# A change to a kernel

A Trainium2 kernel in raw Bass. Each change is traced through the code before it is run; then its result is given, and at the end why.

## The inputs

From the reference program:

~~~python
kernel_name = 'mk_hybrid_d2_jaxref_r8_d91d5f'
~~~

The reference program's inputs, by name, type and shape:

~~~text
L0_attn_a_x: float32 [32, 256, 128]
L0_attn_a_Wq: float32 [128, 128]
L0_attn_a_bq: float32 [128]
L0_attn_a_Wk: float32 [128, 128]
L0_attn_a_bk: float32 [128]
L0_attn_a_Wv: float32 [128, 128]
L0_attn_a_bv: float32 [128]
L0_attn_a_rel_emb: float32 [16, 511]
L0_attn_b_qkv_w: float32 [384, 128]
L0_attn_b_qkv_b: float32 [384]
L0_attn_b_out_w: float32 [128, 128]
L0_attn_b_out_b: float32 [128]
L0_ffn_Wg: float32 [8, 128]
L0_ffn_ln_scale: float32 [8, 128]
L0_ffn_ln_bias: float32 [8, 128]
L0_ffn_W1: float32 [8, 128, 32]
L0_ffn_b1: float32 [8, 32]
L0_ffn_W2: float32 [8, 32, 128]
L0_ffn_b2: float32 [8, 128]
L1_attn_a_Wq: float32 [128, 128]
L1_attn_a_bq: float32 [128]
L1_attn_a_Wk: float32 [128, 128]
L1_attn_a_bk: float32 [128]
L1_attn_a_Wv: float32 [128, 128]
L1_attn_a_bv: float32 [128]
L1_attn_a_Wo: float32 [128, 128]
L1_attn_a_bo: float32 [128]
L1_attn_a_rel_emb: float32 [257, 8]
L1_attn_b_w_qkv: float32 [3072, 128]
L1_attn_b_w_out: float32 [128, 1024]
L1_ffn_w_shared_in: float32 [128, 256]
L1_ffn_w_shared_out: float32 [128, 128]
L1_ffn_w1_shared: float32 [128, 256]
L1_ffn_w2: float32 [8, 128, 128]
L1_ffn_w_gate: float32 [128, 8]
L1_ffn_gate_bias: float32 [8]
~~~

## The kernel

This version passes the check below. Parts that the changes do not touch are left out, as marked.

~~~python
import numpy as np
import concourse.bass as bass
from concourse import mybir
from contextlib import ExitStack
F32 = mybir.dt.float32
BF16 = mybir.dt.bfloat16
ALU = mybir.AluOpType
ACT = mybir.ActivationFunctionType
AX = mybir.AxisListType
P = 128
D = 128
SEQ = 256
TPB = SEQ // P
NH = 16
DH = D // NH
# ... lines 16 to 23 left out
BIG = 3.0e38
def chain(engine, sem, base):
    done = [0]
    def step(instruction):
        done[0] += 1
        instruction.then_inc(sem, 1)
    def settle(but=0):
        engine.wait_ge(sem, base + (done[0] - but))
    return step, settle, lambda: done[0]
def core(nc, ctx, n_batches):
    tiles = TPB * n_batches
    sb = lambda name, shape: ctx.enter_context(nc.sbuf_tensor(name, shape, F32))
    return {
        "nc": nc, "batches": n_batches, "tiles": tiles,
        "x": sb("x_stream", [P, tiles + PAD, D]),
        "moments": sb("moments", [P, tiles + PAD, 2]),
# ... lines 40 to 43 left out
        "psum": ctx.enter_context(nc.psum_tensor("banks", [P, 8, 512], F32)),
    }
def load_steps(c, ctx, x_dram, ident_dram):
# ... lines 47 to 49 left out
    sem = nc.alloc_semaphore
    x_loaded = [sem(f"x_loaded{k}") for k in range(n_chunks)]
    ident_loaded, zeroed, stats_done, moments_done = sem("ident_loaded"), sem("zeroed"), sem("l_stats"), sem("l_mom")
    stats = ctx.enter_context(nc.sbuf_tensor("l_stats_sb", [P, 8, 6], F32))
# ... lines 54 to 60 left out
        nc.vector.memset(c["moments"][:, c["tiles"]:, :], 0.0).then_inc(zeroed, 1)
# ... lines 62 to 86 left out
def rstd_steps(c, tag, double):
    nc = c["nc"]
    chain_sem, root_in, root_out = (nc.alloc_semaphore(tag + n) for n in ("r_chain", "r_in", "r_out"))
# ... lines 90 to 94 left out
    def take_rstd(dve):
        step, settle, steps = chain(dve, chain_sem, 0)
# ... lines 97 to 107 left out
        nc.vector.tensor_scalar(shifted, c["moments"][:, :, 1], LN_EPS, None, ALU.add).then_inc(root_in, 1)
# ... lines 109 to 113 left out
            step(nc.vector.tensor_tensor(shifted, shifted, c["moments"][:, :, 1], ALU.mult))
# ... lines 115 to 121 left out
def store_stage(c, out_dram):
    nc = c["nc"]
    with nc.cleanup_on_exit(), ExitStack() as ctx:
        stored = nc.alloc_semaphore("stored")
# ... lines 126 to 134 left out
def later(n, by=1):
    return not isinstance(n, int) or n >= by
def each_pair(engine, count, unit):
    for u in range(2):
        unit(u, u)
    with engine.Fori(1, count // 2) as pair:
        for u in range(2):
            unit(pair * 2 + u, u)
def normalise(engine, c, xh, n, scale, tiles=TPB):
    for t in range(tiles):
        tile = bass.ds(n * tiles + t, 1)
        ins = engine.tensor_scalar(xh[:, t, :], c["x"][:, tile, :].rearrange("p a d -> p (a d)"),
                                      c["moments"][:, tile, 0], scale[:, tile], ALU.subtract, ALU.mult)
    return ins
def normalise_by_pool(pool, nc, c, xh, n, scale, centred, tiles=TPB):
    here = bass.ds(n * tiles, tiles)
# ... lines 151 to 154 left out
MEASURE_STEPS = 2
def updater(c, ctx, tag, tiles=TPB):
    nc = c["nc"]
    sb = lambda name, shape: ctx.enter_context(nc.sbuf_tensor(tag + name, shape, F32))
    fresh, stats, fresh_moments = sb("fresh", [P, tiles, D]), sb("stats", [P, tiles, 6]), sb("fresh_moments", [P, tiles, 2])
    summed, added, measured = (nc.alloc_semaphore(tag + n) for n in ("summed", "added", "measured"))
    def add(n, delta):
        nc.vector.tensor_tensor(fresh[:, :, :], c["x"][:, bass.ds(n * tiles, tiles), :], delta, ALU.add).then_inc(summed, 1)
    def measure(dve, n, step, settle, part):
        if part == 0:
            for t in range(tiles):
                ins = nc.vector.bn_stats(stats[:, t, :], fresh[:, t, :])
            step(ins)
        elif part == 1:
            settle()
            nc.vector.tensor_scalar(c["x"][:, bass.ds(n * tiles, tiles), :], fresh[:, :, :], 0.0, None, ALU.add).then_inc(added, 1)
            for t in range(tiles):
                ins = nc.vector.bn_aggr(fresh_moments[:, t, :], stats[:, t, :])
            step(ins)
        else:
            settle()
            nc.vector.tensor_scalar(c["moments"][:, bass.ds(n * tiles, tiles), :], fresh_moments[:, :, :], 0.0, None,
                                    ALU.add).then_inc(measured, 1)
            dve.wait_ge(measured, n + 1)
    def close(dve, n, step, settle, delta):
        add(n, delta)
        dve.wait_ge(summed, n + 1)
        for part in range(3):
            measure(dve, n, step, settle, part)
    return fresh, summed, added, add, measure, close
def attention_bias_stage(c, w, x_dram, ident_dram):
    nc = c["nc"]
    scale = -1.0 / float(np.sqrt(DH))
    DEPTH = 4
    with nc.cleanup_on_exit(), ExitStack() as ctx:
        sb = lambda name, shape, dt=F32: ctx.enter_context(nc.sbuf_tensor("a_" + name, shape, dt))
        sem = lambda n: nc.alloc_semaphore("a_" + n)
# ... lines 192 to 208 left out
        fresh, summed, added, add, measure, close = updater(c, ctx, "a_")
# ... lines 210 to 213 left out
        weights, bias_in, preset, cleared, bias_neg, bq_ready = (
            sem(n) for n in ("weights", "bias_in", "preset", "cleared", "bias_neg", "bq_ready"))
        xh_done, xt_ps, xt_sb, qk_ps, v_ps, qk_sb, v_sb, parts_done, pool_chain = (
            sem(n) for n in ("xh_done", "xt_ps", "xt_sb", "qk_ps", "v_ps", "qk_sb", "v_sb", "parts_done", "pool_chain"))
        s_ready, m_done, e_done, t_done, ce_done, co_done, av_done, o_done, f_ps, f_done, dve_chain = (
# ... lines 219 to 248 left out
        def _(pool):
# ... lines 250 to 254 left out
            def split(n, u):
# ... lines 256 to 258 left out
                step, settle, steps = chain(pool, pool_chain, n * 2)
# ... lines 260 to 270 left out
        def _(act):
# ... lines 272 to 274 left out
            def copy_xt(n, u):
                act.wait_ge(xt_ps, n + 1)
                if later(n, 2):
                    act.wait_ge(v_ps, n - 1)
                nc.scalar.activation(xt[:, u], ps_xt, ACT.Copy).then_inc(xt_sb, 1)
# ... lines 280 to 333 left out
        def _(dve):
            take_moments(dve)
            take_rstd(dve)
            def norm(n):
                if later(n):
                    dve.wait_ge(xt_ps, n)
                normalise(nc.vector, c, xh, n, c["rstd"]).then_inc(xh_done, 1)
# ... lines 341 to 348 left out
            def maxima(n, s):
# ... lines 350 to 354 left out
                for qt in range(TPB):
                    ins = nc.vector.tensor_tensor_reduce(
                        out=sc[:, at, qt, :], in0=ps_s[:, s % 2, qt * SEQ:(qt + 1) * SEQ], in1=bias[:, s, qt, :],
                        scale=1.0, scalar=BIG, op0=ALU.add, op1=ALU.min, accum_out=nmax[:, at, qt:qt + 1])
# ... lines 359 to 376 left out
            def batch(n, u):
                step, settle, steps = chain(dve, dve_chain, (n - 1) * 3)
# ... lines 379 to 408 left out
            last = c["batches"] - 1
            step, settle, steps = chain(dve, dve_chain, last * 3)
# ... lines 411 to 413 left out
        def _(pe):
# ... lines 415 to 430 left out
            def project_v(n, u):
                if later(n):
                    pe.wait_ge(v_sb, n)
                    pe.wait_ge(xt_sb, n + 2)
# ... lines 435 to 471 left out
            def transpose_out(n):
                pe.wait_ge(o_done, NG * (n + 1))
                pe.wait_ge(xt_sb, n + 3)
# ... lines 475 to 498 left out
            pe.wait_ge(weights, 16 * 5)
# ... lines 500 to 507 left out
            last = c["batches"] - 1
            values(last, last % 2, NG - 1)
            transpose_out(last)
CH = 64
NC = NH * CH // P
NPIECE = 12
def causal_attention_stage(c, w):
    nc = c["nc"]
    scale = -1.0 / float(np.sqrt(CH))
    DEPTH = 4
    with nc.cleanup_on_exit(), ExitStack() as ctx:
        sb = lambda name, shape, dt=F32: ctx.enter_context(nc.sbuf_tensor("c_" + name, shape, dt))
        sem = lambda n: nc.alloc_semaphore("c_" + n)
# ... lines 521 to 531 left out
        fresh, summed, added, add, measure, close = updater(c, ctx, "c_")
# ... lines 533 to 536 left out
        weights, dve_chain = (sem(n) for n in ("weights", "dve_chain"))
        xh_done, xt_ps, xt_sb, piece_ps, act_pieces, dve_pieces = (
            sem(n) for n in ("xh_done", "xt_ps", "xt_sb", "piece_ps", "act_pieces", "dve_pieces"))
        passed, passed_pool, s_ready, m_done, e_done, inverted, n_done, t_done, ce_done, co_done, av_done, o_done, y_ps = (
            sem(n) for n in ("passed", "passed_pool", "s_ready", "m_done", "e_done", "inverted", "n_done", "t_done", "ce_done",
                             "co_done", "av_done", "o_done", "y_ps"))
        n_weights = 16 * 5
        HALF = NPIECE // 2
# ... lines 545 to 548 left out
        def _(sp):
            for dst, src in ((wq, "wq"), (wk, "wk"), (wv, "wv"), (mask, "mask")):
                sp.dma_start(dst[:, :], w[src]).then_inc(weights, 16)
            sp.dma_start(wo[:, :, :], w["wo"]).then_inc(weights, 16)
        @block.gpsimd
        def _(pool):
            def divide(n, s):
                at = s % DEPTH
                pool.wait_ge(inverted, n * NH + s + 1)
                pool.sem_inc(passed_pool, 1)
# ... lines 559 to 566 left out
        def copy_piece(copy, n, u, i):
# ... lines 568 to 573 left out
            t, half = divmod(i - 8, 2)
            return copy(v[:, u, t, half * 512:(half + 1) * 512], bank)
        @block.scalar
        def _(act):
            take_roots(act)
            def copy_xt(n):
                act.wait_ge(xt_ps, n + 1)
                if later(n):
                    act.wait_ge(piece_ps, NPIECE * n)
                nc.scalar.activation(xt[:, :], ps_xt, ACT.Copy).then_inc(xt_sb, 1)
            def piece(n, u, i):
# ... lines 585 to 589 left out
                copy_piece(lambda out, in_: nc.scalar.activation(out, in_, ACT.Copy), n, u, i).then_inc(act_pieces, 1)
            def exps(n, s):
# ... lines 592 to 595 left out
                for t, span in SPAN:
                    ins = nc.scalar.activation(prob[:, at, span], sc[:, at, span], ACT.Exp, bias=nmax[:, at, t:t + 1],
                                               scale=-1.0, accum_out=total[:, at, t:t + 1])
                ins.then_inc(e_done, 1)
            def copy_pt(n, s):
# ... lines 601 to 603 left out
                nc.scalar.activation(pt[:, s % 4, :], ps_t[:, s % 2, 0:P + SEQ], ACT.Copy).then_inc(co_done, 1)
            def copy_out(n, pr):
# ... lines 606 to 608 left out
                nc.scalar.activation(ot[:, pr, :], ps_o[:, pr % 2, 0:SEQ], ACT.Copy).then_inc(o_done, 1)
# ... lines 610 to 631 left out
        def _(dve):
            take_rstd(dve)
            def norm(n):
                if later(n):
                    dve.wait_ge(xt_ps, n)
                normalise(nc.vector, c, xh, n, c["rstd"]).then_inc(xh_done, 1)
# ... lines 638 to 644 left out
            def maxima(n, s):
# ... lines 646 to 649 left out
                dve.sem_inc(passed, 1)
                for t, span in SPAN:
                    in1 = mask[:, P:SEQ] if t == 0 else mask[:, :]
                    ins = nc.vector.tensor_tensor_reduce(
                        out=sc[:, at, span], in0=ps_s[:, s % 2, span], in1=in1, scale=1.0, scalar=BIG, op0=ALU.add,
# ... lines 655 to 670 left out
            norm(0)
            for i in range(1, NPIECE, 2):
                piece(0, 0, i)
            norm(1)
            dve.wait_ge(weights, n_weights)
# ... lines 676 to 679 left out
            def batch(n, u):
                step, settle, steps = chain(dve, dve_chain, (n - 1) * 2)
                for pr in range(NC):
# ... lines 683 to 692 left out
                    if pr in (2, 3, 4) and later(n):
                        dve.wait_ge(summed, n)
                        measure(dve, n - 1, step, settle, pr - 2)
                    if pr == 6:
                        norm(n + 2)
                    invert(*following[1])
            each_pair(dve, c["batches"], batch)
            last = c["batches"] - 1
            step, settle, steps = chain(dve, dve_chain, last * 2)
            add_result(last)
            dve.wait_ge(summed, last + 1)
            for part in range(3):
                measure(dve, last, step, settle, part)
        @block.tensor
        def _(pe):
            def transpose_x(n):
                pe.wait_ge(xh_done, n + 1)
                if later(n):
                    pe.wait_ge(dve_pieces, HALF * n)
                for t in range(TPB):
                    ins = nc.tensor.transpose(ps_xt[:, t * P:(t + 1) * P], xh[:, t, :], c["ident"][:, :])
                ins.then_inc(xt_ps, 1)
            def piece(n, i):
                if i == 0:
                    pe.wait_ge(xt_sb, n + 1)
                elif i >= 2:
                    pe.wait_ge(dve_pieces if i % 2 else act_pieces, HALF * n + i // 2)
# ... lines 720 to 725 left out
                else:
                    t, half = divmod(i - 8, 2)
                    ins = nc.tensor.matmul(bank, xt[:, t * P:(t + 1) * P], wv[:, half * 512:(half + 1) * 512], start=True, stop=True)
                ins.then_inc(piece_ps, 1)
            def scores(n, u, pr):
                if pr == 0:
                    pe.wait_ge(act_pieces, HALF * n + 4)
                    pe.wait_ge(dve_pieces, HALF * n + 4)
                if pr or later(n):
                    pe.wait_ge(m_done, n * NH + 2 * pr)
                for t, span in reversed(SPAN):
                    for j in range(2):
                        rows = slice(j * CH, (j + 1) * CH)
# ... lines 739 to 748 left out
            def values(n, u, ch):
                pe.wait_ge(ce_done, n * NC + ch + 1)
                pe.wait_ge(co_done, n * NC + ch + 1)
                if ch == 0:
                    pe.wait_ge(act_pieces, HALF * (n + 1))
                    pe.wait_ge(dve_pieces, HALF * (n + 1))
                if ch >= 2 or later(n):
                    pe.wait_ge(o_done, n * NC + ch - 1)
                if ch == 1 and later(n):
                    pe.wait_ge(summed, n)
                for t in range(TPB):
                    for j in range(2):
                        head = 2 * ch + j
                        queries = slice(0, SEQ) if t == 0 else slice(P, SEQ)
                        weights_t = pt[:, head % 4, 0:SEQ] if t == 0 else pt[:, head % 4, SEQ:SEQ + P]
                        ins = nc.tensor.matmul(ps_o[j * CH:(j + 1) * CH, ch % 2, queries], v[:, u, t, head * CH:(head + 1) * CH],
                                               weights_t, start=t == 0, stop=t == TPB - 1, tile_position=(0, j * CH))
                ins.then_inc(av_done, 1)
            def project_out(n):
                pe.wait_ge(o_done, NC * (n + 1))
                for t in range(TPB):
                    for ch in range(NC):
                        ins = nc.tensor.matmul(ps_y[:, t * P:(t + 1) * P], ot[:, ch, t * P:(t + 1) * P], wo[:, ch, :],
                                               start=ch == 0, stop=ch == NC - 1)
                ins.then_inc(y_ps, 1)
            pe.wait_ge(weights, n_weights)
            transpose_x(0)
            for i in range(NPIECE):
                piece(0, i)
            scores(0, 0, 0)
            scores(0, 0, 1)
            def batch(n, u):
                for pr in range(NC):
                    for j in range(2):
                        transpose_p(n, 2 * pr + j)
                    if pr == 0:
                        transpose_x(n + 1)
                    for i in AT_PAIR[pr]:
                        piece(n + 1, i)
                    if pr == 0 and later(n):
                        project_out(n - 1)
                    scores(n, u, pr + 2) if pr + 2 < NC else scores(n + 1, 1 - u, pr + 2 - NC)
                    values(n, u, pr)
            each_pair(pe, c["batches"], batch)
            last = c["batches"] - 1
            project_out(last)
def gated_expert_stage(c, w, tag, out_dram=None):
    nc = c["nc"]
# ... lines 797 to 802 stand in the diff
        w_in = sb("w_in", [P, 2, 2, H])
        w_so, w2, wg = sb("w_so", [P, D]), sb("w2", [P, NE, D]), sb("wg", [P, NE])
        gbias, order = sb("gbias", [P, BT, NE]), sb("order", [P, BT, NE])
        xh, xt = sb("xh", [P, BT, D]), sb("xt", [P, 2, BTOK])
        gate = sb("gate", [P, 2, BTOK])
        hid = sb("hid", [P, 2, 2, BTOK])
# ... lines 809 to 822 stand in the diff
        block = ctx.enter_context(nc.Block())
        @block.sync
        def _(sp):
            for dst, src in ((w_in, "in"), (w_so, "shared_out"), (w2, "w2"), (wg, "gate"), (gbias, "gbias"), (order, "order")):
                sp.dma_start(dst[tuple(slice(None) for _ in dst.shape)], w[src]).then_inc(weights, 16)
            if out_dram is not None:
                dst = out_dram.rearrange("b (t p) d -> p (b t) d", p=P)
                def store(n, u):
                    here = bass.ds(n * BT, BT)
                    sp.wait_ge(added, n + 1)
                    sp.dma_start(dst[:, here, :], c["x"][:, here, :]).then_inc(stored, 16)
                each_pair(sp, blocks, store)
                sp.wait_ge(stored, 16 * blocks)
        @block.tensor
        def _(pe):
            def transpose_x(n):
                pe.wait_ge(xh_done, n + 1)
                if later(n):
                    pe.wait_ge(logit_sb, n)
                for t in range(BT):
                    ins = nc.tensor.transpose(ps_xt[:, t * P:(t + 1) * P], xh[:, t, :], c["ident"][:, :])
                ins.then_inc(xt_ps, 1)
            def logits(n, u):
                pe.wait_ge(xt_sb, n + 1)
                for t in range(BT):
                    ins = nc.tensor.matmul(ps_logit[:, t, :], xt[:, u, t * P:(t + 1) * P], wg[:, :], start=True, stop=True)
                ins.then_inc(logit_ps, 1)
            def hidden(n, u, k):
                if k or later(n):
                    pe.wait_ge(hid_done, n * 2 + k)
                for ab in range(2):
                    ins = nc.tensor.matmul(ps_ab[:, ab], w_in[:, k, ab, :], xt[:, u], start=True, stop=True)
                ins.then_inc(ab_ps, 1)
# ... lines 856 to 875 stand in the diff
            transpose_x(0)
            logits(0, 0)
            hidden(0, 0, 0)
            transpose_x(1)
# ... lines 880 to 892 stand in the diff
        def _(pool):
            def norm(n):
# ... lines 895 to 904 stand in the diff
            def copy_xt(n, u):
                act.wait_ge(xt_ps, n + 1)
# ... lines 907 to 912 stand in the diff
                    act.wait_ge(hid_done, n * 2 + k - 1)
                nc.scalar.activation(gate[:, k, :], ps_ab[:, 0], ACT.Silu).then_inc(gate_sb, 1)
# ... lines 915 to 928 stand in the diff
            dve.sem_inc(rstd_done, 1)
            wide = lambda t: t.rearrange("p (a o) -> p a o", o=1).broadcast_to([P, BT, NE])
            def multiply(n, u, k):
                dve.wait_ge(gate_sb, n * 2 + k + 1)
                if later(n, 2):
                    dve.wait_ge(r_ps if k else so_ps, n * 4 - 4 if k else n - 1)
                nc.vector.tensor_tensor(hid[:, u, k, :], gate[:, k, :], ps_ab[:, 1], ALU.mult).then_inc(hid_done, 1)
            def gate_front(n, g_step, g_settle):
                dve.wait_ge(logit_ps, n + 1)
                nc.vector.tensor_tensor(logit[:, :, :], ps_logit, gbias[:, :, :], ALU.add).then_inc(logit_sb, 1)
                dve.wait_ge(logit_sb, n + 1)
                g_step(nc.vector.tensor_reduce(peak[:, :], logit[:, :, :], AX.X, ALU.max))
                g_settle()
                nc.vector.tensor_tensor(logit[:, :, :], logit[:, :, :], wide(peak[:, :]), ALU.subtract).then_inc(exp_in, 1)
            def gate_back(n, u, i, g_step, g_settle):
                if i == 0:
                    dve.wait_ge(exp_out, n + 1)
                    g_step(nc.vector.tensor_reduce(total[:, :], prob[:, :, :], AX.X, ALU.add))
                    return
                g_settle()
                if i == 1:
                    g_step(nc.vector.reciprocal(total[:, :], total[:, :]))
                elif i == 2:
                    g_step(nc.vector.tensor_tensor(prob[:, :, :], prob[:, :, :], wide(total[:, :]), ALU.mult))
                elif i < 8:
                    g_step(pick_step(nc, i - 3, pick1[:, :, :], prob[:, :, :], order[:, :, :], peak[:, :], cand[:, :, :]))
                elif i == 8:
                    g_step(nc.vector.scalar_tensor_tensor(left[:, :, :], pick1[:, :, :], -2.0, prob[:, :, :], ALU.mult, ALU.add))
                elif i < 14:
                    g_step(pick_step(nc, i - 9, pick2[:, :, :], left[:, :, :], order[:, :, :], peak[:, :], cand[:, :, :]))
# ... lines 959 to 988 stand in the diff
            multiply(0, 0, 0)
# ... lines 990 to 1010 stand in the diff
EH = 32
NHALF = NE * EH // P
def pick_step(nc, i, picked, values, order, peak, cand):
    wide = lambda t: t.rearrange("p (a o) -> p a o", o=1).broadcast_to([P, BT, NE])
    if i == 0:
        return nc.vector.tensor_reduce(peak, values, AX.X, ALU.max)
    if i == 1:
        return nc.vector.tensor_tensor(cand, values, wide(peak), ALU.is_equal)
    if i == 2:
        return nc.vector.tensor_tensor(cand, cand, order, ALU.mult)
    if i == 3:
        return nc.vector.tensor_reduce(peak, cand, AX.X, ALU.max)
    return nc.vector.tensor_tensor(picked, cand, wide(peak), ALU.is_equal)
def expert_stage(c, w, tag):
    nc = c["nc"]
    blocks = c["tiles"] // BT
    with nc.cleanup_on_exit(), ExitStack() as ctx:
        sb = lambda name, shape, dt=F32: ctx.enter_context(nc.sbuf_tensor(tag + name, shape, dt))
        sem = lambda n: nc.alloc_semaphore(tag + n)
        w1, w1s, b1 = sb("w1", [P, NE, EH]), sb("w1s", [P, NE, EH]), sb("b1", [P, NHALF])
        lns, lnb, wg = (sb(n, [P, NE]) for n in ("lns", "lnb", "wg"))
        own = sb("own", [P, NHALF, NE])
        foldsum = sb("foldsum", [P, NHALF])
        folded = sb("folded", [P, NHALF, NE])
        w2, b2 = sb("w2", [P, NHALF, D]), sb("b2", [NE, D])
        spread32, spread = sb("spread32", [NE, NHALF, P]), sb("spread", [NE, NHALF, P], BF16)
        order = sb("order", [P, BT, NE])
        xh, xt = sb("xh", [P, BT, D]), sb("xt", [P, 2, BTOK])
        hid, masked = (sb(n, [P, 2, NHALF, BTOK]) for n in ("hid", "masked"))
        peak, cand, picked = sb("peak", [P, BT]), sb("cand", [P, BT, NE]), sb("picked", [P, BT, NE])
        pick32, pick16 = sb("pick32", [NE, 2, BTOK]), sb("pick16", [NE, 2, BTOK], BF16)
        fresh, summed, added, add, measure, close = updater(c, ctx, tag, BT)
        ps_xt, ps_h, ps_small, ps_pick, ps_mask, ps_y = (
            c["psum"][:, 0], c["psum"][:, 1:3], c["psum"][:, 3], c["psum"][:, 4], c["psum"][:, 5:7], c["psum"][:, 7])
        ps_logit = ps_small[:, 0:BT * NE].rearrange("p (t e) -> p t e", e=NE)
        ps_fold = ps_small[:, 64:64 + NHALF * NE].rearrange("p (t e) -> p t e", e=NE)
        weights, rstd_done, centred, fold_ps, ready, w_chain, dve_chain = (
            sem(n) for n in ("weights", "rstd_done", "centred", "fold_ps", "ready", "w_chain", "dve_chain"))
        xh_done, xt_ps, xt_sb, h_ps, logit_ps, h_sb, picked_done, pick_ps, pick_sb, mask_ps, masked_done, y_ps = (
            sem(n) for n in ("xh_done", "xt_ps", "xt_sb", "h_ps", "logit_ps", "h_sb", "picked_done", "pick_ps", "pick_sb",
# ... lines 1051 to 1053 left out
        block = ctx.enter_context(nc.Block())
        @block.sync
        def _(sp):
            for dst, src in ((w1, "w1"), (b1, "b1"), (lns, "lns"), (lnb, "lnb"), (wg, "wg"), (own, "own"), (w2, "w2"),
                             (b2, "b2"), (spread32, "spread"), (order, "order")):
                sp.dma_start(dst[tuple(slice(None) for _ in dst.shape)], w[src]).then_inc(weights, 16)
        @block.tensor
        def _(pe):
            pe.wait_ge(weights, n_weights)
# ... lines 1063 to 1067 left out
            def transpose_x(n):
                pe.wait_ge(xh_done, n + 1)
                if later(n):
                    pe.wait_ge(xt_sb, n)
                for t in range(BT):
                    ins = nc.tensor.transpose(ps_xt[:, t * P:(t + 1) * P], xh[:, t, :], c["ident"][:, :])
                ins.then_inc(xt_ps, 1)
            def products(n, u):
                pe.wait_ge(xt_sb, n + 1)
# ... lines 1077 to 1079 left out
                for t in range(BT):
                    ins = nc.tensor.matmul(ps_logit[:, t, :], xt[:, u, t * P:(t + 1) * P], wg[:, :], start=True, stop=True)
                ins.then_inc(logit_ps, 1)
# ... lines 1083 to 1086 left out
            def pick(n):
# ... lines 1088 to 1090 left out
                for t in range(BT):
# ... lines 1092 to 1100 left out
            def back(n, u):
                pe.wait_ge(masked_done, n + 1)
                if later(n):
                    pe.wait_ge(summed, n)
                for t in range(BT):
# ... lines 1106 to 1110 left out
            def unit(n, u):
                products(n + 1, 1 - u)
                spread_picks(n, u)
                if later(n):
                    back(n - 1, 1 - u)
                transpose_x(n + 2)
                pick(n + 1)
# ... lines 1118 to 1121 left out
            each_pair(pe, blocks, unit)
            back(blocks - 1, (blocks - 1) % 2)
        @block.gpsimd
        def _(pool):
            def norm(n):
                if later(n):
                    pool.wait_ge(xt_ps, n)
                normalise_by_pool(pool, nc, c, xh, n, c["rstd2"], centred, BT).then_inc(xh_done, 1)
            pool.wait_ge(rstd_done, 1)
            norm(0)
            norm(1)
            each_pair(pool, blocks, lambda n, u: norm(n + 2))
        @block.scalar
        def _(act):
            take_roots(act)
            def copy_xt(n, u):
                act.wait_ge(xt_ps, n + 1)
                if later(n, 2):
                    act.wait_ge(h_ps, n - 1)
                nc.scalar.activation(xt[:, u], ps_xt, ACT.Copy).then_inc(xt_sb, 1)
            def ahead(n, u):
                act.wait_ge(h_ps, n + 1)
                if later(n, 2):
                    act.wait_ge(masked_done, n - 1)
                for k in range(NHALF):
                    ins = nc.scalar.activation(hid[:, u, k, :], ps_h[:, k], ACT.Gelu, bias=b1[:, k:k + 1])
                ins.then_inc(h_sb, 1)
                copy_xt(n + 1, 1 - u)
                act.wait_ge(pick_ps, n + 1)
                if later(n, 2):
                    act.wait_ge(y_ps, n - 1)
                nc.scalar.activation(pick16[:, u, :], ps_pick[0:NE, :], ACT.Copy)
                nc.scalar.activation(pick32[:, u, :], ps_pick[0:NE, :], ACT.Copy).then_inc(pick_sb, 1)
            act.wait_ge(ready, 1)
            copy_xt(0, 0)
            ahead(0, 0)
            each_pair(act, blocks, lambda n, u: ahead(n + 1, 1 - u))
        @block.vector
        def _(dve):
            take_rstd(dve)
            dve.sem_inc(rstd_done, 1)
            w_step, w_settle, _ = chain(dve, w_chain, 0)
            dve.wait_ge(weights, n_weights)
# ... lines 1165 to 1173 left out
            def choose(n, step, settle):
                dve.wait_ge(logit_ps, n + 1)
# ... lines 1176 to 1194 left out
            def unit(n, u):
                step, settle, steps = chain(dve, dve_chain, n * 6)
                choose(n + 1, step, settle)
                mask(n, u)
                if later(n):
                    finish(n - 1, step, settle)
                else:
                    dve.sem_inc(dve_chain, MEASURE_STEPS)
                assert steps() == (6 if later(n) else 4)
            choose(0, w_step, w_settle)
            each_pair(dve, blocks, unit)
            step, settle, steps = chain(dve, dve_chain, blocks * 6)
# ... lines 1207 to 1209 left out
def linear_attention_stage(c, w):
# ... lines 1211 to 1213 left out
    with nc.cleanup_on_exit(), ExitStack() as ctx:
        sb = lambda name, shape, dt=F32: ctx.enter_context(nc.sbuf_tensor("b_" + name, shape, dt))
        sem = lambda n: nc.alloc_semaphore("b_" + n)
# ... lines 1217 to 1230 left out
        fresh, summed, added, add, measure, close = updater(c, ctx, "b_")
# ... lines 1232 to 1236 left out
        weights, preset, rstd_done, centred, dve_chain, measure_chain, passed, ordered, order_ps, placed = (
            sem(n) for n in ("weights", "preset", "rstd_done", "centred", "dve_chain", "measure_chain", "passed", "ordered",
                             "order_ps", "placed"))
        xh_done, xt_ps, xt_sb, qk_ps, v_ps, raw_done, qk_sb, v_sb, kn_sum, kn_done, kv_ps, kv_sb = (
            sem(n) for n in ("xh_done", "xt_ps", "xt_sb", "qk_ps", "v_ps", "raw_done", "qk_sb", "v_sb", "kn_sum", "kn_done",
                             "kv_ps", "kv_sb"))
        s_ready, m_done, av_done, o_done, f_ps, f_done, at_ps, at_sb, y_ps, y_used = (
            sem(n) for n in ("s_ready", "m_done", "av_done", "o_done", "f_ps", "f_done", "at_ps", "at_sb", "y_ps", "y_used"))
# ... lines 1245 to 1248 left out
        def _(sp):
            for dst, src in ((wq, "wq"), (wk, "wk"), (wv, "wv"), (wo, "wo"), (bv, "bv"), (bk_row, "bk_row"), (bo, "bo"),
                             (bqk, "bqk"), (own, "own"), (causal, "causal")):
                sp.dma_start(dst[:, :], w[src]).then_inc(weights, 16)
        @block.gpsimd
        def _(pool):
            def norm(n):
                if later(n):
                    pool.wait_ge(xt_ps, n)
                normalise_by_pool(pool, nc, c, xh, n, c["rstd"], centred).then_inc(xh_done, 1)
# ... lines 1259 to 1262 left out
            pool.wait_ge(rstd_done, 1)
            norm(0)
            norm(1)
            def features(n, u):
# ... lines 1267 to 1269 left out
                pool.sem_inc(passed, 1)
# ... lines 1271 to 1283 left out
        def _(act):
            take_roots(act)
            def copy_xt(n, u):
                act.wait_ge(xt_ps, n + 1)
                if later(n, 2):
                    act.wait_ge(v_ps, n - 1)
                nc.scalar.activation(xt[:, u], ps_xt, ACT.Copy).then_inc(xt_sb, 1)
# ... lines 1291 to 1296 left out
            def copy_out(n, half):
                act.wait_ge(av_done, n * NG + 2 * half + 2)
                if half == 0 and later(n):
                    act.wait_ge(f_ps, n)
                nc.scalar.activation(ot[:, 2 * half:2 * half + 2, :].rearrange("p g q -> p (g q)"), ps_o,
                                     ACT.Copy).then_inc(o_done, 1)
            def copy_att(n):
# ... lines 1304 to 1306 left out
                nc.scalar.activation(att_t[:, :], ps_at, ACT.Copy).then_inc(at_sb, 1)
# ... lines 1308 to 1322 left out
        def _(dve):
            take_rstd(dve)
            dve.sem_inc(rstd_done, 1)
# ... lines 1326 to 1338 left out
            def state(n, u):
# ... lines 1340 to 1342 left out
                nc.vector.tensor_tensor(kv[:, u, :, 0:KV], ps_kv.rearrange("p (h v) -> p h v", v=KV), own_by[:, :, :],
                                        ALU.mult).then_inc(kv_sb, 1)
            def mask(n, k):
# ... lines 1346 to 1349 left out
                nc.vector.tensor_tensor(am[:, k].rearrange("p b i t q -> p (b i t) q"),
                                        ps_s[:, two].rearrange("p b (j q) -> p (b j) q", q=P), every_block, ALU.mult).then_inc(m_done, 1)
            def divide(n, step, settle):
# ... lines 1353 to 1358 left out
                nc.vector.tensor_tensor(att[:, :, :].rearrange("p t (h d) -> p (t h) d", d=DH), outs[:, :, 0:DH],
                                        rec[:, :].rearrange("p (a o) -> p a o", o=1).broadcast_to([P, TPB * NH, DH]),
                                        ALU.mult).then_inc(f_done, 1)
            def divide_chain(n):
                return chain(dve, dve_chain, n * 2)[0:2]
            def measure_all(n):
                step, settle, steps = chain(dve, measure_chain, n * MEASURE_STEPS)
                dve.wait_ge(summed, n + 1)
# ... lines 1367 to 1369 left out
            def add_result(n):
                dve.wait_ge(y_ps, n + 1)
                nc.vector.tensor_tensor(delta[:, :, :], ps_y.rearrange("p (t d) -> p t d", t=TPB),
                                        bo[:, :].rearrange("p (o d) -> p o d", o=1).broadcast_to([P, TPB, D]), ALU.add).then_inc(y_used, 1)
# ... lines 1374 to 1407 left out
            last = c["batches"] - 1
# ... lines 1409 to 1412 left out
        def _(pe):
# ... lines 1414 to 1439 left out
            def scores(n, u, half):
# ... lines 1441 to 1444 left out
                for i in range(2):
                    for t in range(TPB):
                        here, at = slice(t * P, (t + 1) * P), (i * TPB + t) * P
# ... lines 1448 to 1519 left out
            last = c["batches"] - 1
# ... lines 1521 to 1525 left out
NUNIT = P // UQ
REL_W = SEQ + P - 1
def attention_relative_stage(c, w):
    nc = c["nc"]
    scale = -1.0 / float(np.sqrt(DH))
    with nc.cleanup_on_exit(), ExitStack() as ctx:
        sb = lambda name, shape, dt=F32: ctx.enter_context(nc.sbuf_tensor("r_" + name, shape, dt))
        sem = lambda n: nc.alloc_semaphore("r_" + n)
# ... lines 1534 to 1548 left out
        fresh, summed, added, add, measure, close = updater(c, ctx, "r_")
# ... lines 1550 to 1552 left out
        weights, preset, bq_ready, table_chain, table_done, pool_chain, dve_chain = (
            sem(n) for n in ("weights", "preset", "bq_ready", "table_chain", "table_done", "pool_chain", "dve_chain"))
        xh_done, xt_ps, xt_sb, qk_ps, v_ps, qk_sb, v_sb, parts_done, stacked, spread_done = (
            sem(n) for n in ("xh_done", "xt_ps", "xt_sb", "qk_ps", "v_ps", "qk_sb", "v_sb", "parts_done", "stacked", "spread_done"))
# ... lines 1557 to 1561 left out
        STEPS = NUNIT // 2
# ... lines 1563 to 1589 left out
        def _(pool):
# ... lines 1591 to 1596 left out
            def split(n, u):
# ... lines 1598 to 1602 left out
                step, settle, steps = chain(pool, pool_chain, n * 1)
# ... lines 1604 to 1617 left out
        def _(act):
            take_roots(act)
            def copy_xt(n, u):
                act.wait_ge(xt_ps, n + 1)
                if later(n, 2):
                    act.wait_ge(v_ps, n - 1)
                nc.scalar.activation(xt[:, u], ps_xt, ACT.Copy).then_inc(xt_sb, 1)
# ... lines 1625 to 1702 left out
        def _(dve):
            take_rstd(dve)
            bvb = bv[:, :].rearrange("p (o h d) -> p o h d", o=1, h=NH).broadcast_to([P, TPB, NH, DH])
            def norm(n):
                if later(n):
                    dve.wait_ge(xt_ps, n)
                normalise(nc.vector, c, xh, n, c["rstd"]).then_inc(xh_done, 1)
# ... lines 1710 to 1741 left out
            def batch(n, u):
                step, settle, steps = chain(dve, dve_chain, (n - 1) * 3)
# ... lines 1744 to 1760 left out
            step, settle, steps = chain(dve, table_chain, 0)
# ... lines 1762 to 1779 left out
            last = c["batches"] - 1
            step, settle, steps = chain(dve, dve_chain, last * 3)
# ... lines 1782 to 1787 left out
        def _(pe):
# ... lines 1789 to 1906 left out
            last = c["batches"] - 1
# ... lines 1908 to 1912 left out
def lay_out(inputs):
# ... lines 1914 to 1963 left out
    hidden = a["L1_ffn_w_shared_out"].shape[0]
# ... lines 1965 to 2005 left out
~~~

## The check

Each version is built for the chip and then run in the instruction-level simulator with its race detector on. The run must end, and the outputs must be finite and agree with the reference within bounds. A version can fail by a data race, a semaphore race, a deadlock, NaN or inf, wrong values, a read of memory that it has not written, or a refusal by the build. The simulator fills memory that was never written with NaN and refuses most reads of bytes that still belong to an earlier tile.

## Change 1, to the kernel above

~~~diff
--- before.py
+++ after.py
@@ -797,6 +797,7 @@
     blocks = c["tiles"] // BT
     H = w["shared_out"].shape[0]
     HALF = NE // 2
+    PAIR = 2
     with nc.cleanup_on_exit(), ExitStack() as ctx:
         sb = lambda name, shape, dt=F32: ctx.enter_context(nc.sbuf_tensor(tag + name, shape, dt))
         sem = lambda n: nc.alloc_semaphore(tag + n)
@@ -809,14 +810,21 @@
         logit, prob, left, cand, pick1, pick2 = (sb(n, [P, BT, NE]) for n in ("logit", "prob", "left", "cand", "pick1", "pick2"))
         weight = sb("weight", [P, 2, BT, NE])
         peak, total = sb("peak", [P, BT]), sb("total", [P, BT])
-        fresh, summed, added, add, measure, close = updater(c, ctx, tag, BT)
+        acc = sb("acc", [P, BT, D])
+        scaled = sb("scaled", [P, 2, PAIR, HALF, D])
+        sums = sb("sums", [P, PAIR, HALF // 2, D])
+        so = sb("so", [P, 2, BT, D])
+        partial = sb("partial", [P, BT, D])
+        fresh, stats, fresh_moments = sb("fresh", [P, BT, D]), sb("stats", [P, BT, 6]), sb("fresh_moments", [P, BT, 2])
         ps_xt, ps_ab, ps_r, ps_so = c["psum"][:, 0], c["psum"][:, 1:3], c["psum"][:, 3:7], c["psum"][:, 7]
         ps_logit = ps_xt[:, 0:BT * NE].rearrange("p (t e) -> p t e", e=NE)
-        weights, stored, rstd_done, centred, dve_chain, gate_chain = (
-            sem(n) for n in ("weights", "stored", "rstd_done", "centred", "dve_chain", "gate_chain"))
-        xh_done, xt_ps, xt_sb, logit_ps, logit_sb, exp_in, exp_out, ab_ps, gate_sb, hid_done, so_ps, r_ps, r_used, weighed = (
+        weights, stored, rstd_done, centred, dve_chain, gate_chain, pool_chain = (
+            sem(n) for n in ("weights", "stored", "rstd_done", "centred", "dve_chain", "gate_chain", "pool_chain"))
+        xh_done, xt_ps, xt_sb, logit_ps, logit_sb, exp_in, exp_out, ab_ps, gate_sb, hid_done = (
             sem(n) for n in ("xh_done", "xt_ps", "xt_sb", "logit_ps", "logit_sb", "exp_in", "exp_out", "ab_ps", "gate_sb",
-                             "hid_done", "so_ps", "r_ps", "r_used", "weighed"))
+                             "hid_done"))
+        so_ps, so_sb, r_ps, by_act, by_dve, partial_done, weighed, added, summed, measured = (
+            sem(n) for n in ("so_ps", "so_sb", "r_ps", "by_act", "by_dve", "partial_done", "weighed", "added", "summed", "measured"))
         n_weights = 16 * 6
         GATE = 16
         take_roots, take_rstd = rstd_steps(c, tag, double=False)
@@ -856,20 +864,18 @@
             def shared(n, u):
                 pe.wait_ge(hid_done, n * 2 + 1)
                 if later(n):
-                    pe.wait_ge(summed, n)
+                    pe.wait_ge(so_sb, n)
                 for t in range(BT):
                     ins = nc.tensor.matmul(ps_so[:, t * P:(t + 1) * P], hid[:, u, 0, t * P:(t + 1) * P], w_so[:, :], start=True, stop=True)
                 ins.then_inc(so_ps, 1)
             def routed(n, u, k):
                 if k == 0:
                     pe.wait_ge(hid_done, n * 2 + 2)
-                if k >= 2:
-                    pe.wait_ge(r_used, n * 4 + k - 1)
-                elif later(n):
-                    pe.wait_ge(r_used, n * 4 + k - 1)
-                for t in range(2):
-                    tile, half = (k // 2) * 2 + t, k % 2
-                    ins = nc.tensor.matmul(ps_r[:, (k % 2) * 2 + t], hid[:, u, 1, tile * P:(tile + 1) * P],
+                if k >= 2 or later(n):
+                    pe.wait_ge(by_dve if k % 2 else by_act, n * 2 + k // 2)
+                for t in range(PAIR):
+                    tile, half = (k // 2) * PAIR + t, k % 2
+                    ins = nc.tensor.matmul(ps_r[:, half * PAIR + t], hid[:, u, 1, tile * P:(tile + 1) * P],
                                            w2[:, half * HALF:(half + 1) * HALF, :].rearrange("p e d -> p (e d)"), start=True, stop=True)
                 ins.then_inc(r_ps, 1)
             pe.wait_ge(weights, n_weights)
@@ -880,13 +886,13 @@
             hidden(0, 0, 1)
             def unit(n, u):
                 shared(n, u)
+                logits(n + 1, 1 - u)
                 routed(n, u, 0)
-                logits(n + 1, 1 - u)
+                hidden(n + 1, 1 - u, 0)
                 routed(n, u, 1)
-                hidden(n + 1, 1 - u, 0)
                 routed(n, u, 2)
+                hidden(n + 1, 1 - u, 1)
                 transpose_x(n + 2)
-                hidden(n + 1, 1 - u, 1)
                 routed(n, u, 3)
             each_pair(pe, blocks, unit)
         @block.gpsimd
@@ -895,10 +901,31 @@
                 if later(n):
                     pool.wait_ge(xt_ps, n)
                 normalise_by_pool(pool, nc, c, xh, n, c["rstd"], centred, BT).then_inc(xh_done, 1)
+            def gather(n, u, half, step, settle):
+                pool.wait_ge(by_act, n * 2 + half + 1)
+                if half:
+                    settle()
+                step(nc.gpsimd.tensor_tensor(sums[:, :, :, :], scaled[:, half, :, 0:HALF // 2, :], scaled[:, half, :, HALF // 2:, :], ALU.add))
+                settle()
+                step(nc.gpsimd.tensor_tensor(sums[:, :, 0, :], sums[:, :, 0, :], sums[:, :, 1, :], ALU.add))
+                settle()
+                pool.wait_ge(so_sb, n + 1)
+                if later(n):
+                    pool.wait_ge(summed if out_dram is None else added, n)
+                here = slice(half * PAIR, (half + 1) * PAIR)
+                step(nc.gpsimd.tensor_tensor(partial[:, here, :], sums[:, :, 0, :], so[:, u, here, :], ALU.add))
+                settle()
+                pool.sem_inc(partial_done, 1)
+            def unit(n, u):
+                step, settle, steps = chain(pool, pool_chain, n * 6)
+                norm(n + 2)
+                gather(n, u, 0, step, settle)
+                gather(n, u, 1, step, settle)
+                assert steps() == 6
             pool.wait_ge(rstd_done, 1)
             norm(0)
             norm(1)
-            each_pair(pool, blocks, lambda n, u: norm(n + 2))
+            each_pair(pool, blocks, unit)
         @block.scalar
         def _(act):
             take_roots(act)
@@ -907,6 +934,11 @@
                 if later(n, 2):
                     act.wait_ge(ab_ps, (n - 1) * 2)
                 nc.scalar.activation(xt[:, u], ps_xt, ACT.Copy).then_inc(xt_sb, 1)
+            def copy_so(n, u):
+                act.wait_ge(so_ps, n + 1)
+                if later(n, 2):
+                    act.wait_ge(partial_done, (n - 1) * 2)
+                nc.scalar.activation(so[:, u].rearrange("p t d -> p (t d)"), ps_so, ACT.Copy).then_inc(so_sb, 1)
             def silu(n, k):
                 act.wait_ge(ab_ps, n * 2 + k + 1)
                 if later(n):
@@ -915,14 +947,32 @@
             def exp(n):
                 act.wait_ge(exp_in, n + 1)
                 nc.scalar.activation(prob[:, :, :], logit[:, :, :], ACT.Exp).then_inc(exp_out, 1)
-            def ahead(n, u):
-                exp(n)
-                silu(n, 0)
-                copy_xt(n + 1, 1 - u)
-                silu(n, 1)
+            def scale(n, u, half):
+                if half == 0:
+                    act.wait_ge(weighed, n + 1)
+                act.wait_ge(r_ps, n * 4 + 2 * half + 1)
+                if later(n):
+                    act.wait_ge(partial_done, n * 2 + half - 1)
+                for t in range(PAIR):
+                    for e in range(HALF):
+                        tile = half * PAIR + t
+                        ins = nc.scalar.activation(scaled[:, half, t, e, :], ps_r[:, t, e * D:(e + 1) * D], ACT.Copy,
+                                                   scale=weight[:, u, tile, e:e + 1])
+                ins.then_inc(by_act, 1)
             copy_xt(0, 0)
-            ahead(0, 0)
-            each_pair(act, blocks, lambda n, u: ahead(n + 1, 1 - u))
+            exp(0)
+            silu(0, 0)
+            copy_xt(1, 1)
+            silu(0, 1)
+            def unit(n, u):
+                copy_so(n, u)
+                scale(n, u, 0)
+                exp(n + 1)
+                silu(n + 1, 0)
+                scale(n, u, 1)
+                silu(n + 1, 1)
+                copy_xt(n + 2, u)
+            each_pair(act, blocks, unit)
         @block.vector
         def _(dve):
             take_rstd(dve)
@@ -959,30 +1009,49 @@
                 elif i == 14:
                     g_step(nc.vector.tensor_tensor(pick1[:, :, :], pick1[:, :, :], pick2[:, :, :], ALU.add))
                 else:
+                    if later(n, 2):
+                        dve.wait_ge(by_act, n * 2 - 2)
                     nc.vector.tensor_tensor(weight[:, u, :, :], prob[:, :, :], pick1[:, :, :], ALU.mult).then_inc(weighed, 1)
-            def add_shared(n):
-                dve.wait_ge(so_ps, n + 1)
-                add(n, ps_so.rearrange("p (t d) -> p t d", t=BT))
-                dve.wait_ge(summed, n + 1)
-                dve.wait_ge(weighed, n + 1)
-            def add_routed(n, u, k, step, settle, between=None):
-                dve.wait_ge(r_ps, n * 4 + k + 1)
+            def accumulate(n, u, half, step, settle, between):
+                dve.wait_ge(r_ps, n * 4 + 2 * half + 2)
+                if half == 0:
+                    dve.wait_ge(weighed, n + 1)
                 for e in range(HALF):
-                    for t in range(2):
-                        tile, expert = (k // 2) * 2 + t, (k % 2) * HALF + e
-                        acc = fresh[:, tile, :]
-                        ins = nc.vector.scalar_tensor_tensor(acc, ps_r[:, (k % 2) * 2 + t, e * D:(e + 1) * D],
-                                                             weight[:, u, tile, expert:expert + 1], acc, ALU.mult, ALU.add)
-                        last = e == HALF - 1 and t == 1
+                    for t in range(PAIR):
+                        tile = half * PAIR + t
+                        base = acc[:, tile, :] if e else c["x"][:, bass.ds(n * BT + tile, 1), :].rearrange("p a d -> p (a d)")
+                        ins = nc.vector.scalar_tensor_tensor(acc[:, tile, :], ps_r[:, PAIR + t, e * D:(e + 1) * D],
+                                                             weight[:, u, tile, HALF + e:HALF + e + 1], base, ALU.mult, ALU.add)
+                        last = e == HALF - 1 and t == PAIR - 1
                         if last:
-                            ins.then_inc(r_used, 1)
+                            ins.then_inc(by_dve, 1)
                         else:
                             step(ins)
-                        if between:
-                            between(e * 2 + t)
+                        between(e * PAIR + t)
                         if not last:
                             settle(but=1)
-                dve.wait_ge(r_used, n * 4 + k + 1)
+                dve.wait_ge(by_dve, n * 2 + half + 1)
+            def close(n, step, settle):
+                here = c["x"][:, bass.ds(n * BT, BT), :]
+                dve.wait_ge(partial_done, n * 2 + 2)
+                if out_dram is not None:
+                    nc.vector.tensor_tensor(here, acc[:, :, :], partial[:, :, :], ALU.add).then_inc(added, 1)
+                    dve.wait_ge(added, n + 1)
+                    return
+                nc.vector.tensor_tensor(fresh[:, :, :], acc[:, :, :], partial[:, :, :], ALU.add).then_inc(summed, 1)
+                dve.wait_ge(summed, n + 1)
+                for t in range(BT):
+                    ins = nc.vector.bn_stats(stats[:, t, :], fresh[:, t, :])
+                step(ins)
+                settle()
+                nc.vector.tensor_scalar(here, fresh[:, :, :], 0.0, None, ALU.add).then_inc(added, 1)
+                for t in range(BT):
+                    ins = nc.vector.bn_aggr(fresh_moments[:, t, :], stats[:, t, :])
+                step(ins)
+                settle()
+                nc.vector.tensor_scalar(c["moments"][:, bass.ds(n * BT, BT), :], fresh_moments[:, :, :], 0.0, None,
+                                        ALU.add).then_inc(measured, 1)
+                dve.wait_ge(measured, n + 1)
             dve.wait_ge(weights, n_weights)
             g_step, g_settle, g_steps = chain(dve, gate_chain, 0)
             gate_front(0, g_step, g_settle)
@@ -990,21 +1059,23 @@
             multiply(0, 0, 1)
             for i in range(GATE):
                 gate_back(0, 0, i, g_step, g_settle)
+            assert g_steps() == GATE
+            CLOSE = MEASURE_STEPS if out_dram is None else 0
+            STEPS = 2 * (PAIR * HALF - 1) + CLOSE
             def unit(n, u):
-                step, settle, steps = chain(dve, dve_chain, n * (4 * 7 + MEASURE_STEPS))
+                step, settle, steps = chain(dve, dve_chain, n * STEPS - CLOSE if later(n) else 0)
                 g_step, g_settle, g_steps = chain(dve, gate_chain, (n + 1) * GATE)
-                add_shared(n)
-                add_routed(n, u, 0, step, settle)
                 gate_front(n + 1, g_step, g_settle)
-                add_routed(n, u, 1, step, settle)
+                if later(n):
+                    close(n - 1, step, settle)
                 multiply(n + 1, 1 - u, 0)
-                add_routed(n, u, 2, step, settle, lambda i: gate_back(n + 1, 1 - u, i, g_step, g_settle))
+                accumulate(n, u, 0, step, settle, lambda i: gate_back(n + 1, 1 - u, i, g_step, g_settle))
                 multiply(n + 1, 1 - u, 1)
-                add_routed(n, u, 3, step, settle, lambda i: gate_back(n + 1, 1 - u, 8 + i, g_step, g_settle))
-                for part in range(3):
-                    measure(dve, n, step, settle, part)
-                assert steps() == 4 * 7 + MEASURE_STEPS and g_steps() == GATE
+                accumulate(n, u, 1, step, settle, lambda i: gate_back(n + 1, 1 - u, 8 + i, g_step, g_settle))
+                assert steps() == STEPS - (0 if later(n) else CLOSE) and g_steps() == GATE
             each_pair(dve, blocks, unit)
+            step, settle, steps = chain(dve, dve_chain, blocks * STEPS - CLOSE)
+            close(blocks - 1, step, settle)
 BT = 4
 BTOK = BT * P
 NE = 8
~~~

### Trace

1. The hunks in order.
   - Hunk 1 adds `PAIR = 2`.
   - Hunk 2 drops `updater` and adds SBUF `acc`, `scaled`, `sums`, `so`, `partial`, `fresh`, `stats`, `fresh_moments`. It removes semaphore `r_used` and adds `so_sb`, `by_act`, `by_dve`, `partial_done`, `pool_chain`.
   - Hunk 3 changes the waits of `shared` (bank 7) and `routed` (banks 3 to 6).
   - Hunk 4 reorders the PE unit.
   - Hunk 5 gives Pool `gather` and a new unit.
   - Hunks 6 and 7 give ACT `copy_so`, `scale` and a new order.
   - Hunk 8 adds a `by_act` wait before `weight` and replaces `add_shared`/`add_routed` by `accumulate` and `close`.
   - Hunk 9 reorders the DVE unit, recounts its chain and adds a final `close`.

2. Banks 3 to 6. `routed(n,u,k)` writes `ps_r[:, half * PAIR + t]`: k=0 and 2 use banks 3,4; k=1 and 3 use banks 5,6. `scale` reads `ps_r[:, t]` (3,4) after `r_ps` 4n+2·half+1, which is 4n+1 for k=0 and 4n+3 for k=2. `accumulate` reads `ps_r[:, PAIR + t]` (5,6) after 4n+2 and 4n+4. For reuse at n=0, k=2 waits `by_act` 1 and k=3 waits `by_dve` 1. At n=5, k=0 waits `by_act` 10, the end of `scale(4,1)`, and k=1 waits `by_dve` 10. The two reader engines never share a bank, so the collision rule of the Trainium skill's PSUM page is respected.

3. Bank 7. `shared(n)` waits `so_sb` n; `copy_so(n-1)` made it n. The reader `copy_so(n)` waits `so_ps` n+1. DVE no longer reads this bank. Closed.

4. Bank 0. It holds both transposes and logits. `logits(n+1)` waits `xt_sb` n+2, so `copy_xt(n+1)` has read the transpose. `transpose_x(n+2)` waits `logit_sb` n+2, so `gate_front(n+1)` has read the logits. ACT reads bank 0 only after `xt_ps`, later than both. Closed.

5. `xt`, `gate`, `hid` under the new order. `copy_xt(n+2,u)` waits `ab_ps` 2(n+1), so `hidden(n,·)` is over, and `logits(n)` is earlier in PE order. `hidden(n+1,·,0)` waits `hid_done` 2n+2, which follows both readers of banks 1,2. `multiply(n+1,·,1)` waits `r_ps` 4n, the last routed product of n-1. At unit 0, `copy_xt(2,0)` has `later(2, 2)` true and waits `ab_ps` 2, given by `hidden(0,0,1)`. Closed.

6. `prob` after `gate_front(n+1)` moved ahead of the `weighed` wait on DVE. Can `exp(n+1)` overwrite `prob` while the `weight` product of gate n still reads it? The old `add_shared` waited `weighed` n+1 first; now DVE waits for it only in `accumulate`. The DVE route to `exp_in` carries no wait on `weighed`. On ACT, however, `scale(n, u, 0)` executes `act.wait_ge(weighed, n + 1)` before `exp(n + 1)`. That line orders it. `pick1` is next written by `gate_back(n+1,·,7)`, after the DVE wait inside `accumulate`.

7. `logit` and `peak`. `gate_front(n+1)` writes `logit` after `gate_back(n,·,0)` waited `exp_out` n+1, so `exp(n)` has read it. The last `peak` reader of gate n was settled by later gate steps.

8. `weight` slots. `gate_back(n+1)` writes slot 1-u, last used by block n-1. The wait with argument n+1 is `by_act` 2(n+1)-2 = 2n, reached by `scale(n-1,1)`. DVE reads of n-1 ended under `by_dve` 2n. For gate 1, slot 1 is fresh and `later(1, 2)` is false. ACT takes experts 0..3 and DVE takes `HALF + e`, so all eight are summed.

9. `scaled`. `scale(n,half)` waits `partial_done` 2n+half-1. `gather(n-1,half)` raises it to 2(n-1)+half+1, the same number. At n=0 no earlier use exists. The increment is `pool.sem_inc` after `settle()`, which waits for the completed Pool operations, so the sequencer increment is not early.

10. `so` and `partial`. `copy_so(n)` waits `partial_done` 2n-2, after `gather(n-2,1)`. `gather` waits `so_sb` n+1 before reading. It writes `partial` only after `summed` n (or `added` n in the final stage), which is `close(n-1)`. `close(n)` waits `partial_done` 2n+2. `out_dram` picks the matching semaphore on both sides.

11. Pool chain. Three steps per half give 6, and the base is `n * 6`. Each dependent addition has a `settle()` between. Operands are all SBUF; out and inputs are [P,2,2,128], then [P,2,128]. Each core keeps its own partitions, and the waits are present anyway.

12. DVE chain. `accumulate` has 8 operations: 7 stepped, the last raising `by_dve`. Two halves give 14. In a middle gated stage CLOSE=2 and STEPS=16. Unit 0 does 14 steps from base 0; unit 1 starts at 16-2=14 and does 16; unit 2 starts at 30. The final close starts at blocks·16-2. With `out_dram`, STEPS=14 and CLOSE=0. `settle(but=1)` after operation i guarantees i-1, and i+1 depends on i-1. The last, operation 7, depends on 5, guaranteed after 6. Gate steps are 1 in front plus 15 in back, which is 16.

13. `acc`, x, moments. At e=0 the base is x of the same block, so acc becomes x plus the four DVE experts. `partial` adds four ACT experts and the shared result. `close(n-1)` runs before `accumulate(n)` and ends on a wait for `measured` or `added`. Its x write to block n-1 follows `by_dve` of that block; Pool read that block for `norm` before raising `xh_done`, long before its `partial_done`. The store waits `added` n+1. Statistics keep the settle between `bn_stats`, `bn_aggr` and the moments write.

14. Deadlock, unit 0. PE `shared(0)` and `logits(1)` need `xt_sb` 2. `copy_xt(1, 1)` stands in the ACT prologue, fed by `transpose_x(1)`, which needs `logit_sb` 1 from `gate_front(0)`. DVE gets `logit_ps` 2. `routed(0,0)` lets ACT `scale(0,0)` run, then `exp(1)`. `hidden(1,·,0)` has `hid_done` 2, so `silu(1,0)` feeds `multiply(1,0)`. `routed(0,1)` feeds `accumulate(0,0)`, whose `gate_back` finds `exp_out` 2. `routed(0,2)` has `by_act` 1, and `scale(0,1)` waits `r_ps` 3. `hidden(1,·,1)` has `hid_done` 3, `silu(1,1)` and `multiply(1,1)` follow, and `routed(0,3)` has `by_dve` 1.

15. Deadlock, middle unit n=4. DVE `close(3)` wants `partial_done` 8, from `gather(3,1)`. That wants `by_act` 8 and `summed` 3, both from unit 3. `scale(4,0)` wants 7 and `scale(4,1)` wants 8; neither depends on `close(4)`. Pool `norm(6)` wants `xt_ps` 6, from `transpose_x(5)` in PE unit 3, and PE `transpose_x(6)` then wants `xh_done` 7. No cycle. In the last unit, `copy_xt(n+2)` has `transpose_x(n+2)` on PE, and the final close has both gathers.

16. Operands. `scale=weight[...]` is a [P,1] pointer, which the Trainium skill's ScalarE page allows for an activation; its tables page mentions special handling of Copy without forbidding it. `scalar_tensor_tensor` has one PSUM input. Growth per partition is acc 2, scaled 8, sums 2, so 4, partial 2: 18 KiB. The total cannot be formed from the printed lines.

17. Weighing. No fault was found. The riskiest access is `exp(n+1)` writing `prob` after the DVE reorder, closed by ACT's `act.wait_ge(weighed, n + 1)` in `scale`. Residual doubt lies in Copy with a pointer scale and in the unformed space total. The forecast is a pass.

Verdict before the run: it passes the check (chance of passing: 88 in 100).

### Result

The version passed the check. It also gave the right result on a Trainium2 chip.

## Why change 1 passed

A near version deadlocked:

~~~text
DeadlockException: Deadlock detected!
simulate(): machine quiescent with 7 timeline(s) still parked — deadlock:
  The program has branches, so an instruction said to be still to come may never run.
  Core 0: DVE is stuck at I-9967 (TensorTensor, kernel.py:988): g0_logit_ps (Sem110) is 17 and must be >= 18. Everything found on this core that adds to it has run; PE I-8889 (Matmult, kernel.py:856) is the last in program order.
[cut]
~~~

From that version to this one (the hunks that bear on the fault; 4 others are left out):

~~~diff
--- before.py
+++ after.py
@@ -1057,18 +1060,21 @@
             for i in range(GATE):
                 gate_back(0, 0, i, g_step, g_settle)
-            gate_front(1, g_step, g_settle)
-            assert g_steps() == GATE + 1
-            STEPS = 2 * (PAIR * HALF - 1) + (MEASURE_STEPS if out_dram is None else 0)
+            assert g_steps() == GATE
+            CLOSE = MEASURE_STEPS if out_dram is None else 0
+            STEPS = 2 * (PAIR * HALF - 1) + CLOSE
             def unit(n, u):
-                step, settle, steps = chain(dve, dve_chain, n * STEPS)
-                g_step, g_settle, g_steps = chain(dve, gate_chain, (n + 1) * GATE + 1)
+                step, settle, steps = chain(dve, dve_chain, n * STEPS - CLOSE if later(n) else 0)
+                g_step, g_settle, g_steps = chain(dve, gate_chain, (n + 1) * GATE)
+                gate_front(n + 1, g_step, g_settle)
+                if later(n):
+                    close(n - 1, step, settle)
                 multiply(n + 1, 1 - u, 0)
                 accumulate(n, u, 0, step, settle, lambda i: gate_back(n + 1, 1 - u, i, g_step, g_settle))
                 multiply(n + 1, 1 - u, 1)
                 accumulate(n, u, 1, step, settle, lambda i: gate_back(n + 1, 1 - u, 8 + i, g_step, g_settle))
-                gate_front(n + 2, g_step, g_settle)
-                close(n, step, settle)
-                assert steps() == STEPS and g_steps() == GATE
+                assert steps() == STEPS - (0 if later(n) else CLOSE) and g_steps() == GATE
             each_pair(dve, blocks, unit)
+            step, settle, steps = chain(dve, dve_chain, blocks * STEPS - CLOSE)
+            close(blocks - 1, step, settle)
 BT = 4
 BTOK = BT * P
~~~

The easiest place to break is the last trip of the gate lookahead. PE issues `logits(0, 0)` and then `logits(n + 1, 1 - u)` once per unit, so `logit_ps` ends at blocks + 1. The message shows it ending at 17, which gives 16 blocks and a last n of 15.

In this version DVE runs `gate_front(n + 1, ...)`, whose last call is gate 16. Its `dve.wait_ge(logit_ps, n + 1)` asks for 17, which `logits(16)` supplies.

The near version put `gate_front(1, ...)` before the loop and `gate_front(n + 2, ...)` at the end of each unit. Its last call is gate 17 and asks for 18, exactly the parked wait. The message adds that everything found on the core that adds to the semaphore has run. Middle trips had a supplier in the next PE unit; the last trip had none.

The rule comes from the code: a wait needs a producer on every trip, the last included. Moving `gate_front` to the head of the unit, with `close(n - 1)` behind it and a final `close(blocks - 1, ...)`, removes the surplus call and keeps every close.

Against the kernel before change 1, the DVE wait on `weighed` that `add_shared` made ahead of the front is gone; the near version's printed lines show no such wait directly ahead of its front either. `prob` stays safe because ACT runs `act.wait_ge(weighed, n + 1)` in `scale` before `exp(n + 1)`.

The trace in hindsight. The forecast was right. One sentence of step 14 is false in part: `shared(0)` waits for `hid_done` 1 and not for `xt_sb` 2, which only `logits(1)` needs; the deadlock argument holds all the same. Steps 14 and 15 decided the pass by tracing waits for deadlock, and step 6 closed the reordered `prob` access. The near fault's place was covered only in part: step 14 says "DVE gets logit_ps 2" for unit 0, but step 15 checks the last unit only for `copy_xt` and the final close. It never compares the last `gate_front`, needing 17, with the 17 `logits` groups. The result settles both doubts of step 17: the build accepted the Copy with a pointer scale and found the space, and the chip gave the right result. Step 16 left the space total unformed because allocation lines are left out; its 18 KiB growth recounts correctly.

To carry over. When a change moves a software-pipelined stage to another lookahead distance, compare the highest semaphore value its last trip asks for with the total its producer issues, prologue included, because middle trips can all be satisfied while the last is not.
